# A change to a kernel

A Trainium2 kernel in raw Bass. Each change is traced through the code before it is run; then its result is given, and at the end why.

## The inputs

From the reference program:

~~~python
kernel_name = 'mk_adaln_ffn_d1_seqx_r4_4d2ea3'
~~~

The reference program's inputs, by name, type and shape:

~~~text
x: float32 [8, 256, 512]
cond_2048: float32 [8, 512]
L0_cond_W_emb: float32 [512, 1024]
L0_cond_b_emb: float32 [1024]
L0_cond_g_norm: float32 [512]
L0_cond_W_qkv: float32 [512, 1536]
L0_cond_g_q: float32 [32]
L0_cond_g_k: float32 [32]
L0_cond_W_out: float32 [512, 512]
L0_ffn_w1: float32 [1408, 512]
L0_ffn_w2: float32 [512, 1408]
L0_ffn_w3: float32 [1408, 512]
~~~

## The kernel

This version passes the check below. Parts that the changes do not touch are left out, as marked.

~~~python
from contextlib import ExitStack
import concourse.bass as bass
from concourse import mybir
F32 = mybir.dt.float32
F32R = mybir.dt.float32r
BF16 = mybir.dt.bfloat16
I32 = mybir.dt.int32
ALU = mybir.AluOpType
ACT = mybir.ActivationFunctionType
AX = mybir.AxisListType
P = 128
HEADS = 16
RMS_EPS = 1e-6
QUANT_EPS = 1e-5
MAGIC = 1.5 * 2.0**23
RSQRT_BITS = float(0x5F3759DF)
NEWTON = 13
Y_CHAIN = 6
H_CHAIN = 5
BODY_TEXT = """
    load_x 0 / load_res 0 / modulation 0
    gate_up 0 / gate_up 1 / scores 0 / gate_up 2 / scores 1 / square_x 0 / gate_up 3 / scores 2 / square_x 1
    gate_up 4 / scores 3 / rsqrt_x 0 / rsqrt_x 1 / gate_up 5 / scores 4 / rsqrt_x 2 / rsqrt_x 3
    scores 5 / rsqrt_x 4 / rsqrt_x 5 / round_h 0 / scores 6 / rsqrt_x 6 / rsqrt_x 7 / scores 7 / rsqrt_x 8 / rsqrt_x 9
    scores 8 / rsqrt_x 10 / rsqrt_x 11 / scores 9 / rsqrt_x 12 / norm_x 0 / turn_max 0 / place_max 0
    scores 10 / turn_h 0 / scores 11 / turn_h 1 / scores 12 / turn_h 2 / scores 13 / turn_x 0 / scores 14 / turn_x 1
    scores 15 / out 0 / store 0 / load_res 1 / turn_max 1 / place_max 1
    qkv 0 / qkv 1 / qkv 2 / exp 0 / square_qk 0 / gate_up 6 / exp 1 / gate_up 7 / exp 2
    qkv 3 / exp 3 / qkv 4 / qkv 5 / reduce_qk 0 / square_qk 1 / exp 4 / gate_up 8 / exp 5
    pv 0 / reduce_qk 1 / exp 6 / gate_up 9 / normalise 0 / exp 7 / gate_up 10 / exp 8 / gate_up 11 / exp 9
    qkv 6 / split_o 0 / pv 1 / round_h 1 / qkv 7 / exp 10 / square_qk 2 / qkv 8 / normalise 1 / exp 11
    qkv 9 / reduce_qk 2 / qkv 10 / split_o 1 / exp 12 / qkv 11 / square_qk 3 / pv 2 / exp 13 / turn_h 3
    normalise 2 / exp 14 / turn_h 4 / reduce_qk 3 / rsqrt_qk 0 / exp 15 / rsqrt_qk 1 / turn_h 5 / split_o 2
    rsqrt_qk 2 / pv 3 / rsqrt_qk 3 / rsqrt_qk 4 / normalise 3 / rsqrt_qk 5 / rsqrt_qk 6 / out 1 / store 1
    rsqrt_qk 7 / rsqrt_qk 8 / qkv 12 / rsqrt_qk 9 / rsqrt_qk 10 / qkv 13 / rsqrt_qk 11 / rsqrt_qk 12 / qkv 14
    norm_qk 0 / norm_qk 2 / norm_qk 1 / norm_qk 3 / split_o 3
    proj 0 / proj 1 / proj 2 / turn_qk 0 / stack 0 / proj 3 / round_y 0 / proj 4 / turn_qk 1 / stack 1 / proj 5
    turn_y 0 / round_y 1 / turn_qk 2 / stack 2 / turn_qk 3 / stack 3 / qkv 15 / qkv 16 / turn_y 1 / qkv 17
"""
STAGES = {"A1": "load_x modulation square_x rsqrt_x norm_x turn_x qkv square_qk reduce_qk rsqrt_qk norm_qk turn_qk stack",
          "A2": "scores turn_max place_max exp pv normalise split_o proj round_y turn_y",
          "F": "load_res gate_up round_h turn_h out store"}
STAGE_OF = {name: stage for stage, names in STAGES.items() for name in names.split()}
BODY = [(STAGE_OF[w[0]], w[0], int(w[1]) if len(w) > 1 else 0)
        for w in (item.split() for line in BODY_TEXT.strip().splitlines() for item in line.split("/"))]
def ring(banks, *names):
    return banks, [s for s in BODY if s[1] in names and not (s[1] in ("qkv", "proj") and s[2] % 3)]
RINGS = {
    "scores": ring([0, 1], "scores", "turn_max", "exp"),
    "attention": ring([2, 3], "pv", "proj", "turn_y"),
    "projection": ring([4], "turn_x", "qkv", "turn_qk"),
    "ffn": ring([5, 6, 7], "gate_up", "turn_h", "out"),
}
PREP_USES = ([("P", "turn_cond", 0), ("P", "turn_rows", 0), ("P", "mod", 0), ("P", "mod", 1), ("P", "turn_mod", 0),
              ("P", "total", 0)]
             + [("P", "turn_w", 3 * p + k) for p in range(12) for k in range(3 if p not in (3, 7) else 2)])
BANK, NTH, PER, BASE = {}, {}, {}, {}
for _banks, _uses in RINGS.values():
    for _n, _use in enumerate(_uses):
        BANK[_use], NTH[_use] = _banks[_n % len(_banks)], _n // len(_banks)
    for _b in _banks:
        PER[_b], BASE[_b] = sum(BANK[u] == _b for u in _uses), 0
for _n, _use in enumerate(PREP_USES):
    BANK[_use], NTH[_use] = RINGS["ffn"][0][_n % 3], _n // 3
    BASE[BANK[_use]] += 1
def uses_before(use, i):
    return NTH[use] if use[0] == "P" else BASE[BANK[use]] + i * PER[BANK[use]] + NTH[use]
def wait(engine, semaphore, value):
    if not isinstance(value, int) or value > 0:
        engine.wait_ge(semaphore, value)
def block_ffn(nc, x, cond, w_emb, b_emb, g_norm, w_qkv, g_q, g_k, w_out, w1, w2, w3, out):
    BATCH, TOKENS, D = x.shape
    HID = w1.shape[0]
    HD = D // HEADS
    KC = D // P
    HC = HID // P
    TT = TOKENS // P
    QUADS = P // HD
    SLOTS = 6
    CHUNKS = [(0, 512), (512, 512), (1024, HID - 1024)]
    assert TT == 2 and KC == 4 and HD == 32 and QUADS == 4 and HC == 11
    x_v = x.rearrange("b (t p) d -> b p t d", p=P)
    out_v = out.rearrange("b (t p) d -> b p t d", p=P)
    with ExitStack() as ctx:
        def sb(name, shape, dt=F32):
            return ctx.enter_context(nc.sbuf_tensor(name, shape, dt))
        def sem(name):
            return ctx.enter_context(nc.semaphore(name))
        bank = [ctx.enter_context(nc.psum_tensor(f"bank{b}", [P, 512], F32)) for b in range(8)]
        full = [sem(f"full{b}") for b in range(8)]
        empty = [sem(f"empty{b}") for b in range(8)]
        ident = sb("ident", [P, P])
        ones = sb("ones", [P, P])
        magic_col = sb("magic_col", [P, 1])
# ... lines 95 to 109 left out
        gqk = sb("gqk", [P, 1])
# ... lines 111 to 125 left out
        split_hi = sb("split_hi", [P, 2, 2, TOKENS], F32R)
        split_lo = sb("split_lo", [P, 2, 2, TOKENS], F32R)
        q_stack = sb("q_stack", [P, HEADS, TOKENS], F32R)
        k_stack = sb("k_stack", [P, HEADS, TOKENS], F32R)
        neg_max = sb("neg_max", [P, TT, HEADS])
        max_rows = sb("max_rows", [HEADS // 2, 2, TOKENS], F32R)
        probs = sb("probs", [P, SLOTS, TT, TOKENS])
        o_f = sb("o_f", [P, 2, TOKENS])
        o_hi = sb("o_hi", [P, KC, TOKENS], F32R)
        o_lo = sb("o_lo", [P, KC, TOKENS], F32R)
# ... lines 136 to 142 left out
        ffn_buf = sb("ffn_buf", [P, 6, 512])
        h_max = sb("h_max", [P, TT])
        h_rec = sb("h_rec", [P, TT])
        h_kap = sb("h_kap", [P, TT])
        h_out = sb("h_out", [P, TT])
        h_t = sb("h_t", [P, HC, P], BF16)
        h_f = ffn_buf[:, 0:3, :].rearrange("p a n -> p (a n)")[:, 0:HID]
        tanh = ffn_buf[:, 3:5, :]
        x_res = ffn_buf[:, 5, :]
# ... lines 152 to 154 left out
        probs_flat = probs[:, :, :, :].rearrange("p h t n -> p (h t n)")
        emb = [(probs_flat[:, 0:KC * D].rearrange("p (c n) -> p c n", n=D), 0, 0, KC),
# ... lines 157 to 169 left out
        qk_chain, qk_normed, split_hi_ready = sem("qk_chain"), sem("qk_normed"), sem("split_hi_ready")
        stack_loaded = [sem(f"stack_loaded{n}") for n in range(4)]
# ... lines 172 to 175 left out
        res_loaded, stored = sem("res_loaded"), sem("stored")
        block = ctx.enter_context(nc.Block())
        def filled(use, i):
            return full[BANK[use]], uses_before(use, i) + 1
        def emptied(use, i):
            return empty[BANK[use]], uses_before(use, i)
        def drained(use, i):
            return empty[BANK[use]], uses_before(use, i) + 1
        w1_v = w1.rearrange("(c p) d -> p c d", p=P)
        w3_v = w3.rearrange("(c p) d -> p c d", p=P)
        PIECES = 2 * KC + 24
        FIRST_ABS, FIRST_TERNARY = 2 * KC, 2 * KC + 12
        def ffn_piece(p):
            k, c = divmod(p, 4)
            if k < 2:
                lo, hi = 3 * c, min(3 * c + 3, HC)
                return (w1_v, w3_v)[k][:, lo:hi, :], (hi - lo) * D, k, range(lo, hi)
            return w2[c * P:(c + 1) * P, :], HID, 2, range(c, c + 1)
        def turned(p):
            return [u for u in PREP_USES if u[1] == "turn_w" and u[2] // 3 == p]
        def piece_number(name, k):
            return {"w_qkv": 0, "w_out": KC, "w_abs": FIRST_ABS, "ternary": FIRST_TERNARY}[name] + k
        def landed(n):
            return stage_loaded[n % 2], 16 * (n // 2 + 1)
        def merged(steps, extra):
            mixed, n = [], 0
            for k, s in enumerate(steps):
                mixed.append(s)
                while n < len(extra) and n * len(steps) <= k * len(extra):
                    mixed.append(extra[n])
                    n += 1
            return mixed + extra[n:]
        a1_only = [s for s in BODY if s[0] == "A1"]
        at = a1_only.index(("A1", "turn_x", 0))
        PHASES_BEFORE = [
# ... lines 211 to 213 left out
            (0, merged([s for s in BODY if s[0] != "F"], [("P", "ternary", p) for p in range(12)])),
            (1, BODY)]
        PHASES_AFTER = [(BATCH - 1, [s for s in BODY if s[0] != "A1"]), (BATCH, [s for s in BODY if s[0] == "F"])]
        AHEAD = {"A1": 1, "A2": 0, "F": -1}
        def run(engine, step):
            for i, steps in PHASES_BEFORE:
                for stage, name, k in steps:
                    step(name, k, 0 if stage == "P" else i + AHEAD[stage])
            with engine.Fori(2, BATCH - 1) as i:
                for stage, name, k in BODY:
                    step(name, k, i + AHEAD[stage])
            for i, steps in PHASES_AFTER:
                for stage, name, k in steps:
                    step(name, k, i + AHEAD[stage])
        @block.sync
        def _(sp):
            def load_piece(n):
                if n >= 2:
                    m = n - 2
                    if m < FIRST_ABS:
                        sp.wait_ge(w_lo_ready, m + 1)
                    elif m < FIRST_TERNARY:
                        sp.wait_ge(abs_summed, m - FIRST_ABS + 1)
                    else:
                        for use in turned(m - FIRST_TERNARY):
                            sp.wait_ge(*filled(use, 0))
                if n < KC:
                    src, width = w_qkv[n * P:(n + 1) * P, :], 3 * D
                elif n < 2 * KC:
                    src, width = w_out[(n - KC) * P:(n - KC + 1) * P, :], D
                else:
                    src, width = ffn_piece((n - 2 * KC) % 12)[:2]
                dst = landing[n % 2][:, 0:width]
                if len(src.shape) == 3:
                    dst = dst.rearrange("p (c d) -> p c d", d=D)
                sp.dma_start(dst, src).then_inc(stage_loaded[n % 2], 16)
            def address_next():
                sp.wait_ge(rows_loaded, 48)
            def step(name, k, b):
                if name == "vectors":
                    sp.dma_start(cond_sb[:, :], cond).then_inc(rows_loaded, 16)
                    sp.dma_start(rows[0:2 * KC, :], b_emb.rearrange("(c p) -> c p", p=P)).then_inc(rows_loaded, 16)
                    sp.dma_start(rows[2 * KC:3 * KC, :], g_norm.rearrange("(c p) -> c p", p=P))\
                      .then_inc(rows_loaded, 16)
                elif name == "load_x":
                    wait(sp, *filled(("A1", "turn_qk", 3), b - 1))
                    address_next()
                    sp.dma_start(x_in[:, :, :], x_v[b]).then_inc(x_loaded, 16)
                    if isinstance(b, int) and b == 0:
                        emb_v = w_emb.rearrange("(c p) n -> p c n", p=P)
                        for dst, n, lo, hi in emb:
                            sp.dma_start(dst, emb_v[:, lo:hi, n * D:(n + 1) * D]).then_inc(emb_loaded, 16)
                        load_piece(0)
                        load_piece(1)
                        for r in range(QUADS):
                            for col, src in ((gq_col, g_q), (gk_col, g_k)):
                                sp.dma_start(col[HD * r:HD * r + HD, :], src.rearrange("(d a) -> d a", a=1))\
                                  .then_inc(gqk_loaded, 16)
                elif name in ("w_qkv", "w_out", "w_abs", "ternary"):
                    if piece_number(name, k) + 2 < PIECES:
                        load_piece(piece_number(name, k) + 2)
                elif name == "load_res":
                    wait(sp, stored, 16 * (2 * b + k))
                    address_next()
                    sp.dma_start(x_res, x_v[b][:, k, :]).then_inc(res_loaded, 16)
                elif name == "place_max":
                    sp.wait_ge(*drained(("A2", "turn_max", k), b))
                    sp.dma_start(q_stack[3 * HD:3 * HD + 1, 8 * k:8 * k + 8, :].bitcast(F32),
                                 max_rows[:, k, :].bitcast(F32)).then_inc(max_placed[k], 16)
                elif name == "store":
                    sp.wait_ge(*drained(("F", "out", k), b))
                    address_next()
                    sp.dma_start(out_v[b][:, k, :], x_res).then_inc(stored, 16)
                elif name == "stack":
                    half, is_k = divmod(k, 2)
                    stack = k_stack if is_k else q_stack
                    sp.wait_ge(split_hi_ready, 4 * b + k + 1)
                    for row, src in ((0, split_hi), ((1 if is_k else 2), split_hi), ((2 if is_k else 1), split_lo)):
                        if src is split_lo:
                            sp.wait_ge(*drained(("A1", "turn_qk", k), b))
                        for r in range(QUADS):
                            sp.dma_start(stack[HD * row:HD * row + HD, 8 * half + r:8 * half + r + 5:4, :].bitcast(F32),
                                         src[HD * r:HD * r + HD, is_k, :, :].bitcast(F32))\
                              .then_inc(stack_loaded[k], 16)
            run(sp, step)
            sp.wait_ge(stored, 16 * TT * BATCH)
        STACK_DMAS = 16 * 3 * QUADS
        @block.gpsimd
        def _(pool):
            def step(name, k, b):
                if name == "vectors":
                    pool.memset(ident[:, :], 0.0).then_inc(ident_made, 1)
                    pool.wait_ge(ident_made, 1)
                    pool.affine_select(out=ident[:, :], in_=ident[:, :], compare_op=ALU.not_equal, fill=1.0,
                                       base=0, pattern=[[-1, P]], channel_multiplier=1).then_inc(ident_made, 1)
                elif name == "turn_x":
                    pool.wait_ge(x_hi_ready, 2 * b + k + 1)
                    wait(pool, *filled(("A1", "qkv", 15), b - 1))
                    pool.tensor_tensor(x_lo[:, 2 * k:2 * k + 2, :].rearrange("p c n -> p (c n)"), scratch[:, k, :],
                                       x_hi[:, 2 * k:2 * k + 2, :].rearrange("p c n -> p (c n)").bitcast(F32),
                                       ALU.subtract).then_inc(x_lo_ready, 1)
                elif name == "square_qk":
                    t, part = divmod(k, 2)
                    pool.wait_ge(*drained(("A1", "qkv", 3 * k), b))
                    if k < 2:
                        pool.wait_ge(x_lo_ready, 2 * b + 2)
                    else:
                        pool.wait_ge(qk_reduced, 4 * b + k - 1)
                    pool.tensor_tensor(scratch[:, k % 2, :], qk[:, t, part, :], qk[:, t, part, :], ALU.mult)\
                        .then_inc(qk_squared, 1)
                elif name == "norm_qk":
                    t, part = divmod(k, 2)
                    pool.wait_ge(qk_chain, NEWTON * (b + 1))
                    v = qk[:, t, part, :].rearrange("p (h d) -> p h d", d=HD)
                    r = nt_qk[:, 3, HEADS * k:HEADS * k + HEADS].unsqueeze(2).to_broadcast([P, HEADS, HD])
                    pool.tensor_tensor(v, v, r, ALU.mult).then_inc(qk_normed, 1)
                elif name == "split_o":
                    pool.wait_ge(o_hi_ready, 4 * b + k + 1)
                    wait(pool, *filled(("A2", "proj", 3), b - 1))
                    pool.tensor_tensor(o_lo[:, k, :], o_f[:, k % 2, :], o_hi[:, k, :].bitcast(F32), ALU.subtract)\
                        .then_inc(o_lo_ready, 1)
            run(pool, step)
        @block.scalar
        def _(act):
            def step(name, k, b):
# ... lines 339 to 389 left out
                elif name == "qkv" and k % 3 == 2:
# ... lines 391 to 393 left out
                    if n < 4:
                        wait(act, *filled(("A1", "turn_qk", 3), b - 1))
                        act.copy(qk[:, n // 2, n % 2, :], bank[BANK[use]][:, :]).then_inc(empty[BANK[use]], 1)
                    else:
                        wait(act, *filled(("A2", "pv", 2), b - 1))
                        wait(act, *filled(("A2", "pv", 3), b - 1))
                        act.copy(v_sb[:, n - 4, :], bank[BANK[use]][:, :]).then_inc(empty[BANK[use]], 1)
                elif name == "turn_qk":
                    use, is_k = ("A1", "turn_qk", k), k % 2
                    act.wait_ge(*filled(use, b))
                    if k >= 2:
                        act.wait_ge(stack_loaded[k - 2], STACK_DMAS * (b + 1))
                    else:
                        wait(act, stack_loaded[k + 2], STACK_DMAS * b)
                    dst = split_hi[:, is_k, :, :].rearrange("p c n -> p (c n)")
                    if is_k:
                        act.copy(dst, bank[BANK[use]][:, :]).then_inc(split_hi_ready, 1)
                    else:
                        if isinstance(b, int) and b == 0:
                            act.wait_ge(gqk_ready, 1)
                        act.activation(dst, bank[BANK[use]][:, :], ACT.Copy, scale=gqk[:, 0:1])\
                           .then_inc(split_hi_ready, 1)
                elif name == "turn_max":
                    use = ("A2", "turn_max", k)
# ... lines 418 to 434 left out
                elif name == "round_y":
                    use = ("A2", "proj", 3 * k)
                    act.wait_ge(y_chain, Y_CHAIN * (2 * b + k) + 4)
                    wait(act, *(filled(("A2", "turn_y", 0), b) if k else filled(("A2", "turn_y", 1), b - 1)))
                    act.activation(y_f[:, :], bank[BANK[use]][:, :], ACT.Identity, bias=magic_col[:, 0:1],
                                   scale=y_scale[:, k:k + 1]).then_inc(empty[BANK[use]], 1)
                elif name == "turn_y":
                    use = ("A2", "turn_y", k)
                    act.wait_ge(*filled(use, b))
                    wait(act, *filled(("F", "gate_up", 6 * k + 4), b - 1))
                    wait(act, *filled(("F", "gate_up", 6 * k + 5), b - 1))
                    act.activation(y_t[:, :, k * P:(k + 1) * P],
# ... lines 447 to 457 left out
                elif name == "round_h":
                    act.wait_ge(h_chain, H_CHAIN * (2 * b + k) + 4)
                    act.activation(h_f, h_f, ACT.Identity, bias=magic_col[:, 0:1], scale=h_kap[:, k:k + 1])\
# ... lines 461 to 471 left out
        def _(pe):
            def split_product(dst, part, parts, start_of):
                a, w = parts
                for c in range(KC):
                    ins = pe.matmul(dst, a(c), w(c), start=(part == 0 and c == 0), stop=(part == 2 and c == KC - 1))
                return ins
            def step(name, k, b):
# ... lines 479 to 554 left out
                elif name == "turn_qk":
# ... lines 556 to 558 left out
                    pe.wait_ge(qk_normed, 4 * b + 2 + 2 * is_k)
# ... lines 560 to 565 left out
                elif name == "scores":
                    use = ("A2", "scores", k)
                    if k % 8 == 0:
                        for n in (k // 4, k // 4 + 1):
                            pe.wait_ge(stack_loaded[n], STACK_DMAS * (b + 1))
# ... lines 571 to 625 left out
                elif name == "turn_y":
                    use = ("A2", "turn_y", k)
                    pe.wait_ge(*drained(("A2", "proj", 3 * k), b))
                    wait(pe, *emptied(use, b))
                    for c in range(KC):
                        ins = pe.transpose(bank[BANK[use]][:, c * P:(c + 1) * P], y_f[:, c * P:(c + 1) * P], ident[:, :])
                    ins.then_inc(full[BANK[use]], 1)
                elif name == "gate_up":
# ... lines 634 to 636 left out
                    if m == 0:
                        pe.wait_ge(*drained(("A2", "turn_y", t), b))
# ... lines 639 to 645 left out
                elif name == "turn_h":
# ... lines 647 to 649 left out
                    for c in range(4 * q, min(4 * q + 4, HC)):
                        ins = pe.transpose(bank[BANK[use]][:, (c - 4 * q) * P:(c - 4 * q + 1) * P],
                                           h_f[:, c * P:(c + 1) * P], ident[:, :])
# ... lines 653 to 663 left out
        def _(dve):
# ... lines 665 to 684 left out
            def step(name, k, b):
# ... lines 686 to 766 left out
                elif name == "turn_qk":
                    use, is_k = ("A1", "turn_qk", k), k % 2
                    dve.wait_ge(*filled(use, b))
                    dve.wait_ge(split_hi_ready, 4 * b + k + 1)
                    dst = split_lo[:, is_k, :, :].rearrange("p c n -> p (c n)")
                    hi = split_hi[:, is_k, :, :].rearrange("p c n -> p (c n)").bitcast(F32)
                    if is_k:
                        ins = dve.tensor_tensor(dst, bank[BANK[use]][:, :], hi, ALU.subtract)
                    else:
                        ins = dve.scalar_tensor_tensor(out=dst, in0=bank[BANK[use]][:, :], scalar=gqk[:, 0:1], in1=hi,
# ... lines 777 to 800 left out
                    dve.tensor_reduce(y_max[:, col], bank[BANK["A2", "proj", 3 * t]][:, :], AX.X, ALU.max,
                                      apply_absolute_value=True).then_inc(y_chain, 1)
# ... lines 803 to 812 left out
                elif name == "gate_up" and k % 2 == 1:
# ... lines 814 to 820 left out
                    dve.wait_ge(*filled(up, b))
                    dve.wait_ge(*drained(gate, b))
                    if m % 3 == 0:
                        for q in range(3):
                            wait(dve, *(filled(("F", "turn_h", q), b) if m else filled(("F", "turn_h", 3 + q), b - 1)))
                    dve.tensor_tensor(h_f[:, lo:lo + width], th, bank[BANK[up]][:, 0:width], ALU.mult)\
                       .then_inc(empty[BANK[up]], 1)
                elif name == "round_h":
                    base = H_CHAIN * (2 * b + k)
                    col = slice(k, k + 1)
                    for c in (1, 3, 5):
                        dve.wait_ge(*drained(("F", "gate_up", 6 * k + c), b))
                    dve.tensor_reduce(h_max[:, col], h_f, AX.X, ALU.max,
                                      apply_absolute_value=True).then_inc(h_chain, 1)
                    dve.wait_ge(h_chain, base + 1)
                    dve.tensor_scalar(h_max[:, col], h_max[:, col], y_gu[:, col], QUANT_EPS, ALU.mult, ALU.max)\
# ... lines 837 to 844 left out
                elif name == "out":
                    use = ("F", "out", k)
                    dve.wait_ge(*filled(use, b))
                    dve.wait_ge(res_loaded, 16 * (2 * b + k + 1))
                    dve.wait_ge(h_chain, H_CHAIN * (2 * b + k + 1))
                    dve.scalar_tensor_tensor(out=x_res, in0=bank[BANK[use]][:, :], scalar=h_out[:, k:k + 1],
                                             in1=x_res, op0=ALU.mult, op1=ALU.add)\
# ... lines 852 to 857 left out
_INS = ["x", "cond_2048", "L0_cond_W_emb", "L0_cond_b_emb", "L0_cond_g_norm", "L0_cond_W_qkv", "L0_cond_g_q",
        "L0_cond_g_k", "L0_cond_W_out", "L0_ffn_w1", "L0_ffn_w2", "L0_ffn_w3"]
def kernel(**inputs):
# ... lines 861 to 866 left out
    for name in _INS:
        a = _np.ascontiguousarray(inputs[name])
        arrays[f"in_{name}"] = a
        aps[name] = nc.dram_tensor(f"in_{name}", a.shape, _mybir.dt.from_np(a.dtype), kind="ExternalInput").ap()
    out = nc.dram_tensor("out_0", inputs["x"].shape, _mybir.dt.float32, kind="ExternalOutput").ap()
# ... lines 872 to 877 left out
~~~

## The check

Each version is built for the chip and then run in the instruction-level simulator with its race detector on. The run must end, and the outputs must be finite and agree with the reference within bounds. A version can fail by a data race, a semaphore race, a deadlock, NaN or inf, wrong values, a read of memory that it has not written, or a refusal by the build. The simulator fills memory that was never written with NaN and refuses most reads of bytes that still belong to an earlier tile.

## Change 1, to the kernel above

~~~diff
--- before.py
+++ after.py
@@ -18,53 +18,50 @@
 Y_CHAIN = 6
 H_CHAIN = 5
 BODY_TEXT = """
-    load_x 0 / load_res 0 / modulation 0
-    gate_up 0 / gate_up 1 / scores 0 / gate_up 2 / scores 1 / square_x 0 / gate_up 3 / scores 2 / square_x 1
-    gate_up 4 / scores 3 / rsqrt_x 0 / rsqrt_x 1 / gate_up 5 / scores 4 / rsqrt_x 2 / rsqrt_x 3
-    scores 5 / rsqrt_x 4 / rsqrt_x 5 / round_h 0 / scores 6 / rsqrt_x 6 / rsqrt_x 7 / scores 7 / rsqrt_x 8 / rsqrt_x 9
-    scores 8 / rsqrt_x 10 / rsqrt_x 11 / scores 9 / rsqrt_x 12 / norm_x 0 / turn_max 0 / place_max 0
-    scores 10 / turn_h 0 / scores 11 / turn_h 1 / scores 12 / turn_h 2 / scores 13 / turn_x 0 / scores 14 / turn_x 1
-    scores 15 / out 0 / store 0 / load_res 1 / turn_max 1 / place_max 1
-    qkv 0 / qkv 1 / qkv 2 / exp 0 / square_qk 0 / gate_up 6 / exp 1 / gate_up 7 / exp 2
-    qkv 3 / exp 3 / qkv 4 / qkv 5 / reduce_qk 0 / square_qk 1 / exp 4 / gate_up 8 / exp 5
-    pv 0 / reduce_qk 1 / exp 6 / gate_up 9 / normalise 0 / exp 7 / gate_up 10 / exp 8 / gate_up 11 / exp 9
-    qkv 6 / split_o 0 / pv 1 / round_h 1 / qkv 7 / exp 10 / square_qk 2 / qkv 8 / normalise 1 / exp 11
-    qkv 9 / reduce_qk 2 / qkv 10 / split_o 1 / exp 12 / qkv 11 / square_qk 3 / pv 2 / exp 13 / turn_h 3
-    normalise 2 / exp 14 / turn_h 4 / reduce_qk 3 / rsqrt_qk 0 / exp 15 / rsqrt_qk 1 / turn_h 5 / split_o 2
-    rsqrt_qk 2 / pv 3 / rsqrt_qk 3 / rsqrt_qk 4 / normalise 3 / rsqrt_qk 5 / rsqrt_qk 6 / out 1 / store 1
-    rsqrt_qk 7 / rsqrt_qk 8 / qkv 12 / rsqrt_qk 9 / rsqrt_qk 10 / qkv 13 / rsqrt_qk 11 / rsqrt_qk 12 / qkv 14
-    norm_qk 0 / norm_qk 2 / norm_qk 1 / norm_qk 3 / split_o 3
-    proj 0 / proj 1 / proj 2 / turn_qk 0 / stack 0 / proj 3 / round_y 0 / proj 4 / turn_qk 1 / stack 1 / proj 5
-    turn_y 0 / round_y 1 / turn_qk 2 / stack 2 / turn_qk 3 / stack 3 / qkv 15 / qkv 16 / turn_y 1 / qkv 17
+    load_x 0 / stack 0 / load_res 0 / load_res 1 / modulation 0
+    gate_up 0 / gate_up 1 / gate_up 2 / gate_up 3 / turn_y 1 / square_x 0 / square_x 1 / rsqrt_x 0 / rsqrt_x 1
+    gate_up 4 / rsqrt_x 2 / rsqrt_x 3 / gate_up 5 / rsqrt_x 4 / rsqrt_x 5
+    gate_up 6 / rsqrt_x 6 / round_h 0 / gate_up 7 / rsqrt_x 7 / rsqrt_x 8 / gate_up 8 / rsqrt_x 9 / gate_up 9 / rsqrt_x 10
+    turn_h 0 / gate_up 10 / rsqrt_x 11 / turn_h 1 / gate_up 11 / rsqrt_x 12 / norm_x 0 / turn_h 2
+    scores 0 / out 0 / store 0 / turn_x 0 / scores 1 / turn_x 1 / round_h 1
+    scores 2 / qkv 0 / scores 3 / qkv 1 / scores 4 / qkv 2 / scores 5 / turn_h 3 / turn_h 4 / scores 6 / turn_h 5
+    scores 7 / square_qk 0 / turn_max 0 / place_max 0 / out 1 / store 1 / scores 8 / qkv 3 / scores 9 / qkv 4
+    scores 10 / qkv 5 / exp 0 / scores 11 / square_qk 1 / qkv 6 / exp 1 / scores 12 / reduce_qk 0 / qkv 7 / exp 2
+    scores 13 / qkv 8 / exp 3 / scores 14 / square_qk 2 / reduce_qk 1 / qkv 9 / exp 4 / scores 15
+    turn_max 1 / place_max 1 / exp 5 / qkv 10 / pv 0 / reduce_qk 2 / exp 6 / normalise 0 / qkv 11 / exp 7 / square_qk 3
+    exp 8 / exp 9 / pv 1 / split_o 0 / exp 10 / reduce_qk 3 / rsqrt_qk 0 / qkv 12 / rsqrt_qk 1 / exp 11 / rsqrt_qk 2
+    normalise 1 / rsqrt_qk 3 / exp 12 / pv 2 / split_o 1 / rsqrt_qk 4 / exp 13 / rsqrt_qk 5 / normalise 2 / rsqrt_qk 6
+    qkv 13 / exp 14 / rsqrt_qk 7 / rsqrt_qk 8 / exp 15 / rsqrt_qk 9 / rsqrt_qk 10 / pv 3 / split_o 2
+    rsqrt_qk 11 / rsqrt_qk 12 / normalise 3 / qkv 14 / norm_qk 0 / norm_qk 2 / split_o 3 / norm_qk 1 / norm_qk 3
+    turn_qk 0 / proj 0 / proj 1 / proj 2 / turn_qk 2 / round_y 0 / proj 3 / proj 4 / turn_qk 1 / proj 5
+    turn_qk 3 / turn_y 0 / qkv 15 / round_y 1 / qkv 16 / qkv 17
 """
-STAGES = {"A1": "load_x modulation square_x rsqrt_x norm_x turn_x qkv square_qk reduce_qk rsqrt_qk norm_qk turn_qk stack",
+STAGES = {"A1": "load_x modulation square_x rsqrt_x norm_x turn_x qkv square_qk reduce_qk rsqrt_qk norm_qk turn_qk",
+          "S": "stack",
           "A2": "scores turn_max place_max exp pv normalise split_o proj round_y turn_y",
           "F": "load_res gate_up round_h turn_h out store"}
+AHEAD = {"A1": 1, "S": 0, "A2": 0, "F": -1, "Y": -1, "P": 0}
 STAGE_OF = {name: stage for stage, names in STAGES.items() for name in names.split()}
-BODY = [(STAGE_OF[w[0]], w[0], int(w[1]) if len(w) > 1 else 0)
-        for w in (item.split() for line in BODY_TEXT.strip().splitlines() for item in line.split("/"))]
-def ring(banks, *names):
-    return banks, [s for s in BODY if s[1] in names and not (s[1] in ("qkv", "proj") and s[2] % 3)]
-RINGS = {
-    "scores": ring([0, 1], "scores", "turn_max", "exp"),
-    "attention": ring([2, 3], "pv", "proj", "turn_y"),
-    "projection": ring([4], "turn_x", "qkv", "turn_qk"),
-    "ffn": ring([5, 6, 7], "gate_up", "turn_h", "out"),
-}
-PREP_USES = ([("P", "turn_cond", 0), ("P", "turn_rows", 0), ("P", "mod", 0), ("P", "mod", 1), ("P", "turn_mod", 0),
-              ("P", "total", 0)]
-             + [("P", "turn_w", 3 * p + k) for p in range(12) for k in range(3 if p not in (3, 7) else 2)])
-BANK, NTH, PER, BASE = {}, {}, {}, {}
-for _banks, _uses in RINGS.values():
-    for _n, _use in enumerate(_uses):
-        BANK[_use], NTH[_use] = _banks[_n % len(_banks)], _n // len(_banks)
-    for _b in _banks:
-        PER[_b], BASE[_b] = sum(BANK[u] == _b for u in _uses), 0
-for _n, _use in enumerate(PREP_USES):
-    BANK[_use], NTH[_use] = RINGS["ffn"][0][_n % 3], _n // 3
-    BASE[BANK[_use]] += 1
-def uses_before(use, i):
-    return NTH[use] if use[0] == "P" else BASE[BANK[use]] + i * PER[BANK[use]] + NTH[use]
+STAGE_OF["turn_y 1"] = "Y"
+BODY = [(STAGE_OF.get(item.strip(), STAGE_OF[item.split()[0]]), item.split()[0], int(item.split()[1]))
+        for line in BODY_TEXT.strip().splitlines() for item in line.split("/")]
+TURNED_W = [3 * p + k for p in range(12) for k in range(3 if p not in (3, 7) else 2)]
+BANKS = {"scores": [0, 1], "turn_max": [0, 1], "exp": [5, 6], "pv": [2, 7], "proj": [2, 7], "turn_y": [7, 2],
+         "turn_x": [4, 3], "qkv": [4, 3], "turn_qk": [4, 3],
+         "gate_up": [5, 6, 7, 2, 3], "turn_h": [7, 2, 5], "out": [6, 5]}
+SETUP_BANKS = [5, 6]
+SETUP_USES = ([("P", "turn_cond", 0), ("P", "turn_rows", 0), ("P", "mod", 0), ("P", "mod", 1), ("P", "turn_mod", 0)],
+              [("P", "total", 0)], [("P", "turn_w", n) for n in TURNED_W])
+def is_use(step):
+    return step[1] in BANKS and not (step[1] in ("qkv", "proj") and step[2] % 3)
+BANK = {}
+for _name, _banks in BANKS.items():
+    for _n, _use in enumerate(u for u in BODY if u[1] == _name and is_use(u)):
+        BANK[_use] = _banks[_n % len(_banks)]
+for _n, _use in enumerate(u for uses in SETUP_USES for u in uses):
+    BANK[_use] = SETUP_BANKS[_n % len(SETUP_BANKS)]
+QK_TURNS = [k for _, name, k in BODY if name == "turn_qk"]
+PER = [sum(BANK[u] == b for u in BODY if is_use(u)) for b in range(8)]
 def wait(engine, semaphore, value):
     if not isinstance(value, int) or value > 0:
         engine.wait_ge(semaphore, value)
@@ -76,7 +73,7 @@
     HC = HID // P
     TT = TOKENS // P
     QUADS = P // HD
-    SLOTS = 6
+    SLOTS = 8
     CHUNKS = [(0, 512), (512, 512), (1024, HID - 1024)]
     assert TT == 2 and KC == 4 and HD == 32 and QUADS == 4 and HC == 11
     x_v = x.rearrange("b (t p) d -> b p t d", p=P)
@@ -123,16 +120,16 @@
         ss_qk = sb("ss_qk", [P, TT * 2 * HEADS])
         nt_qk = sb("nt_qk", [P, 4, TT * 2 * HEADS])
         v_sb = sb("v_sb", [P, TT, D])
-        split_hi = sb("split_hi", [P, 2, 2, TOKENS], F32R)
-        split_lo = sb("split_lo", [P, 2, 2, TOKENS], F32R)
-        q_stack = sb("q_stack", [P, HEADS, TOKENS], F32R)
-        k_stack = sb("k_stack", [P, HEADS, TOKENS], F32R)
+        stacks = sb("stacks", [P, 2, HEADS, TOKENS], F32R)
         neg_max = sb("neg_max", [P, TT, HEADS])
         max_rows = sb("max_rows", [HEADS // 2, 2, TOKENS], F32R)
+        with nc.sbuf_tensor("split", [P, 2 * KC, 2, TOKENS], F32R) as split:
+            pass
         probs = sb("probs", [P, SLOTS, TT, TOKENS])
         o_f = sb("o_f", [P, 2, TOKENS])
-        o_hi = sb("o_hi", [P, KC, TOKENS], F32R)
-        o_lo = sb("o_lo", [P, KC, TOKENS], F32R)
+        with nc.sbuf_tensor("h_second", [P, HID], F32) as h_second:
+            pass
+        o_parts = sb("o_parts", [P, 2, KC, TOKENS], F32R)
         y_max = sb("y_max", [P, TT])
         y_rec = sb("y_rec", [P, TT])
         y_scale = sb("y_scale", [P, TT])
@@ -140,15 +137,19 @@
         y_gu = sb("y_gu", [P, TT])
         y_f = sb("y_f", [P, D])
         y_t = sb("y_t", [P, KC, TOKENS], BF16)
-        ffn_buf = sb("ffn_buf", [P, 6, 512])
+        ffn_buf = sb("ffn_buf", [P, 7, 512])
         h_max = sb("h_max", [P, TT])
         h_rec = sb("h_rec", [P, TT])
         h_kap = sb("h_kap", [P, TT])
         h_out = sb("h_out", [P, TT])
         h_t = sb("h_t", [P, HC, P], BF16)
-        h_f = ffn_buf[:, 0:3, :].rearrange("p a n -> p (a n)")[:, 0:HID]
+        both = stacks[:, :, :, :].rearrange("p s h n -> p (s h) n")
+        q_stack, k_stack = stacks[:, 0, :, :], stacks[:, 1, :, :]
+        o_hi, o_lo = o_parts[:, 0, :, :], o_parts[:, 1, :, :]
+        h_f = [ffn_buf[:, 0:3, :].rearrange("p a n -> p (a n)")[:, 0:HID],
+               h_second[:, :]]
         tanh = ffn_buf[:, 3:5, :]
-        x_res = ffn_buf[:, 5, :]
+        x_res = ffn_buf[:, 5:7, :]
         landing = [ffn_buf[:, 3 * n:3 * n + 3, :].rearrange("p a n -> p (a n)") for n in range(2)]
         qk_flat = qk[:, :, :, :].rearrange("p t a d -> p (t a d)")
         x_in = qk_flat[:, 0:TT * D].rearrange("p (t d) -> p t d", t=TT)
@@ -168,12 +169,13 @@
         mod_picked, x_hi_ready, x_lo_ready = sem("mod_picked"), sem("x_hi_ready"), sem("x_lo_ready")
         qk_squared, qk_reduced = sem("qk_squared"), sem("qk_reduced")
         qk_chain, qk_normed, split_hi_ready = sem("qk_chain"), sem("qk_normed"), sem("split_hi_ready")
-        stack_loaded = [sem(f"stack_loaded{n}") for n in range(4)]
+        stack_loaded = sem("stack_loaded")
         max_placed = [sem(f"max_placed{n}") for n in range(2)]
         den_inverted, o_hi_ready, o_lo_ready = sem("den_inverted"), sem("o_hi_ready"), sem("o_lo_ready")
         y_chain, tanh_ready = sem("y_chain"), sem("tanh_ready")
         h_chain, h_rounded = sem("h_chain"), sem("h_rounded")
-        res_loaded, stored = sem("res_loaded"), sem("stored")
+        res_loaded = [sem(f"res_loaded{t}") for t in range(TT)]
+        stored = [sem(f"stored{t}") for t in range(TT)]
         block = ctx.enter_context(nc.Block())
         def filled(use, i):
             return full[BANK[use]], uses_before(use, i) + 1
@@ -192,11 +194,15 @@
                 return (w1_v, w3_v)[k][:, lo:hi, :], (hi - lo) * D, k, range(lo, hi)
             return w2[c * P:(c + 1) * P, :], HID, 2, range(c, c + 1)
         def turned(p):
-            return [u for u in PREP_USES if u[1] == "turn_w" and u[2] // 3 == p]
+            return [u for u in SETUP_USES[2] if u[2] // 3 == p]
         def piece_number(name, k):
             return {"w_qkv": 0, "w_out": KC, "w_abs": FIRST_ABS, "ternary": FIRST_TERNARY}[name] + k
         def landed(n):
             return stage_loaded[n % 2], 16 * (n // 2 + 1)
+        def split_part(k, low):
+            half, is_k = divmod(k, 2)
+            c = KC * is_k + 2 * half
+            return split[:, c:c + 2, is_k if low else 1 - is_k, :]
         def merged(steps, extra):
             mixed, n = [], 0
             for k, s in enumerate(steps):
@@ -205,21 +211,39 @@
                     mixed.append(extra[n])
                     n += 1
             return mixed + extra[n:]
-        a1_only = [s for s in BODY if s[0] == "A1"]
+        def active(i):
+            return [s for s in BODY if 0 <= i + AHEAD[s[0]] < BATCH]
+        a1_only = active(-1)
         at = a1_only.index(("A1", "turn_x", 0))
         PHASES_BEFORE = [
             (-1, [("P", "vectors", 0)] + a1_only[:at] + [("P", "w_qkv", c) for c in range(KC)]
              + merged(a1_only[at:], [("P", "w_out", c) for c in range(KC)]
                       + [("P", "w_abs", p) for p in range(12)] + [("P", "sums", 0)])),
-            (0, merged([s for s in BODY if s[0] != "F"], [("P", "ternary", p) for p in range(12)])),
+            (0, merged(active(0), [("P", "ternary", p) for p in range(12)])),
             (1, BODY)]
-        PHASES_AFTER = [(BATCH - 1, [s for s in BODY if s[0] != "A1"]), (BATCH, [s for s in BODY if s[0] == "F"])]
-        AHEAD = {"A1": 1, "A2": 0, "F": -1}
+        LOOP = range(2, BATCH - 1)
+        PHASES_AFTER = [(BATCH - 1, active(BATCH - 1)), (BATCH, active(BATCH))]
+        place, used = {}, [0] * 8
+        for i, steps in PHASES_BEFORE + [(i, BODY) for i in LOOP] + PHASES_AFTER:
+            for s in steps:
+                if s[0] == "P":
+                    uses = {"vectors": SETUP_USES[0], "sums": SETUP_USES[1]}.get(s[1], [])
+                    if s[1] == "ternary":
+                        uses = turned(s[2])
+                else:
+                    uses = [s] if is_use(s) else []
+                for use in uses:
+                    place[use, 0 if s[0] == "P" else i + AHEAD[s[0]]] = used[BANK[use]]
+                    used[BANK[use]] += 1
+        def uses_before(use, b):
+            if isinstance(b, int):
+                return place.get((use, b), -1)
+            return b * PER[BANK[use]] + (place[use, 2] - 2 * PER[BANK[use]])
         def run(engine, step):
             for i, steps in PHASES_BEFORE:
                 for stage, name, k in steps:
                     step(name, k, 0 if stage == "P" else i + AHEAD[stage])
-            with engine.Fori(2, BATCH - 1) as i:
+            with engine.Fori(LOOP.start, LOOP.stop) as i:
                 for stage, name, k in BODY:
                     step(name, k, i + AHEAD[stage])
             for i, steps in PHASES_AFTER:
@@ -256,7 +280,7 @@
                     sp.dma_start(rows[2 * KC:3 * KC, :], g_norm.rearrange("(c p) -> c p", p=P))\
                       .then_inc(rows_loaded, 16)
                 elif name == "load_x":
-                    wait(sp, *filled(("A1", "turn_qk", 3), b - 1))
+                    wait(sp, *filled(("A1", "turn_qk", QK_TURNS[-1]), b - 1))
                     address_next()
                     sp.dma_start(x_in[:, :, :], x_v[b]).then_inc(x_loaded, 16)
                     if isinstance(b, int) and b == 0:
@@ -273,9 +297,9 @@
                     if piece_number(name, k) + 2 < PIECES:
                         load_piece(piece_number(name, k) + 2)
                 elif name == "load_res":
-                    wait(sp, stored, 16 * (2 * b + k))
+                    wait(sp, stored[k], 16 * b)
                     address_next()
-                    sp.dma_start(x_res, x_v[b][:, k, :]).then_inc(res_loaded, 16)
+                    sp.dma_start(x_res[:, k, :], x_v[b][:, k, :]).then_inc(res_loaded[k], 16)
                 elif name == "place_max":
                     sp.wait_ge(*drained(("A2", "turn_max", k), b))
                     sp.dma_start(q_stack[3 * HD:3 * HD + 1, 8 * k:8 * k + 8, :].bitcast(F32),
@@ -283,21 +307,22 @@
                 elif name == "store":
                     sp.wait_ge(*drained(("F", "out", k), b))
                     address_next()
-                    sp.dma_start(out_v[b][:, k, :], x_res).then_inc(stored, 16)
+                    sp.dma_start(out_v[b][:, k, :], x_res[:, k, :]).then_inc(stored[k], 16)
                 elif name == "stack":
-                    half, is_k = divmod(k, 2)
-                    stack = k_stack if is_k else q_stack
-                    sp.wait_ge(split_hi_ready, 4 * b + k + 1)
-                    for row, src in ((0, split_hi), ((1 if is_k else 2), split_hi), ((2 if is_k else 1), split_lo)):
-                        if src is split_lo:
-                            sp.wait_ge(*drained(("A1", "turn_qk", k), b))
-                        for r in range(QUADS):
-                            sp.dma_start(stack[HD * row:HD * row + HD, 8 * half + r:8 * half + r + 5:4, :].bitcast(F32),
-                                         src[HD * r:HD * r + HD, is_k, :, :].bitcast(F32))\
-                              .then_inc(stack_loaded[k], 16)
+                    sp.wait_ge(*drained(("A1", "turn_qk", QK_TURNS[-1]), b))
+                    for r in range(QUADS):
+                        rows_of = slice(HD * r, HD * r + HD)
+                        for which, part in ((0, 1), (1, 0)):
+                            sp.dma_start(stacks[0:HD, which, r::QUADS, :].bitcast(F32),
+                                         split[rows_of, KC * which:KC * which + KC, part, :].bitcast(F32))\
+                              .then_inc(stack_loaded, 16)
+                        for row in (1, 2):
+                            sp.dma_start(both[HD * row:HD * row + HD, r::QUADS, :].bitcast(F32),
+                                         split[rows_of, :, row - 1, :].bitcast(F32)).then_inc(stack_loaded, 16)
             run(sp, step)
-            sp.wait_ge(stored, 16 * TT * BATCH)
-        STACK_DMAS = 16 * 3 * QUADS
+            for t in range(TT):
+                sp.wait_ge(stored[t], 16 * BATCH)
+        STACK_DMAS = 16 * 4 * QUADS
         @block.gpsimd
         def _(pool):
             def step(name, k, b):
@@ -392,7 +417,7 @@
                     use = ("A1", "qkv", 3 * n)
                     act.wait_ge(*filled(use, b))
                     if n < 4:
-                        wait(act, *filled(("A1", "turn_qk", 3), b - 1))
+                        wait(act, *filled(("A1", "turn_qk", QK_TURNS[-1]), b - 1))
                         act.copy(qk[:, n // 2, n % 2, :], bank[BANK[use]][:, :]).then_inc(empty[BANK[use]], 1)
                     else:
                         wait(act, *filled(("A2", "pv", 2), b - 1))
@@ -401,17 +426,15 @@
                 elif name == "turn_qk":
                     use, is_k = ("A1", "turn_qk", k), k % 2
                     act.wait_ge(*filled(use, b))
-                    if k >= 2:
-                        act.wait_ge(stack_loaded[k - 2], STACK_DMAS * (b + 1))
-                    else:
-                        wait(act, stack_loaded[k + 2], STACK_DMAS * b)
-                    dst = split_hi[:, is_k, :, :].rearrange("p c n -> p (c n)")
+                    wait(act, stack_loaded, STACK_DMAS * b)
+                    dst = split_part(k, low=False)
+                    src = bank[BANK[use]][:, :].rearrange("p (c n) -> p c n", n=TOKENS)
                     if is_k:
-                        act.copy(dst, bank[BANK[use]][:, :]).then_inc(split_hi_ready, 1)
+                        act.copy(dst, src).then_inc(split_hi_ready, 1)
                     else:
                         if isinstance(b, int) and b == 0:
                             act.wait_ge(gqk_ready, 1)
-                        act.activation(dst, bank[BANK[use]][:, :], ACT.Copy, scale=gqk[:, 0:1])\
+                        act.activation(dst, src, ACT.Copy, scale=gqk[:, 0:1])\
                            .then_inc(split_hi_ready, 1)
                 elif name == "turn_max":
                     use = ("A2", "turn_max", k)
@@ -435,11 +458,11 @@
                 elif name == "round_y":
                     use = ("A2", "proj", 3 * k)
                     act.wait_ge(y_chain, Y_CHAIN * (2 * b + k) + 4)
-                    wait(act, *(filled(("A2", "turn_y", 0), b) if k else filled(("A2", "turn_y", 1), b - 1)))
+                    wait(act, *(filled(("A2", "turn_y", 0), b) if k else filled(("Y", "turn_y", 1), b - 1)))
                     act.activation(y_f[:, :], bank[BANK[use]][:, :], ACT.Identity, bias=magic_col[:, 0:1],
                                    scale=y_scale[:, k:k + 1]).then_inc(empty[BANK[use]], 1)
                 elif name == "turn_y":
-                    use = ("A2", "turn_y", k)
+                    use = ("Y" if k else "A2", "turn_y", k)
                     act.wait_ge(*filled(use, b))
                     wait(act, *filled(("F", "gate_up", 6 * k + 4), b - 1))
                     wait(act, *filled(("F", "gate_up", 6 * k + 5), b - 1))
@@ -457,7 +480,7 @@
                                    scale=y_g[:, m // 3:m // 3 + 1]).then_inc(tanh_ready, 1)
                 elif name == "round_h":
                     act.wait_ge(h_chain, H_CHAIN * (2 * b + k) + 4)
-                    act.activation(h_f, h_f, ACT.Identity, bias=magic_col[:, 0:1], scale=h_kap[:, k:k + 1])\
+                    act.activation(h_f[k], h_f[k], ACT.Identity, bias=magic_col[:, 0:1], scale=h_kap[:, k:k + 1])\
                        .then_inc(h_rounded, 1)
                 elif name == "turn_h":
                     use, (t, q) = ("F", "turn_h", k), divmod(k, 3)
@@ -556,7 +579,7 @@
                     use = ("A1", "turn_qk", k)
                     half, is_k = divmod(k, 2)
                     wait(pe, *emptied(use, b))
-                    pe.wait_ge(qk_normed, 4 * b + 2 + 2 * is_k)
+                    pe.wait_ge(qk_normed, 4 * b + (4 if is_k else 2))
                     for c in range(2):
                         for t in range(TT):
                             at_ = c * TOKENS + t * P
@@ -565,9 +588,8 @@
                     ins.then_inc(full[BANK[use]], 1)
                 elif name == "scores":
                     use = ("A2", "scores", k)
-                    if k % 8 == 0:
-                        for n in (k // 4, k // 4 + 1):
-                            pe.wait_ge(stack_loaded[n], STACK_DMAS * (b + 1))
+                    if k == 0:
+                        pe.wait_ge(stack_loaded, STACK_DMAS * (b + 1))
                     wait(pe, *emptied(use, b))
                     for t in range(TT):
                         ins = pe.matmul(bank[BANK[use]][:, t * TOKENS:(t + 1) * TOKENS],
@@ -624,7 +646,7 @@
                     if part == 2:
                         ins.then_inc(full[BANK[use]], 1)
                 elif name == "turn_y":
-                    use = ("A2", "turn_y", k)
+                    use = ("Y" if k else "A2", "turn_y", k)
                     pe.wait_ge(*drained(("A2", "proj", 3 * k), b))
                     wait(pe, *emptied(use, b))
                     for c in range(KC):
@@ -635,7 +657,7 @@
                     lo, width = CHUNKS[m // 2]
                     w = w3t if m % 2 else w1t
                     if m == 0:
-                        pe.wait_ge(*drained(("A2", "turn_y", t), b))
+                        pe.wait_ge(*drained(("Y" if t else "A2", "turn_y", t), b))
                         if isinstance(b, int) and b == 0 and t == 0:
                             pe.wait_ge(*drained(turned(11)[-1], 0))
                     wait(pe, *emptied(use, b))
@@ -649,7 +671,7 @@
                     wait(pe, *emptied(use, b))
                     for c in range(4 * q, min(4 * q + 4, HC)):
                         ins = pe.transpose(bank[BANK[use]][:, (c - 4 * q) * P:(c - 4 * q + 1) * P],
-                                           h_f[:, c * P:(c + 1) * P], ident[:, :])
+                                           h_f[t][:, c * P:(c + 1) * P], ident[:, :])
                     ins.then_inc(full[BANK[use]], 1)
                 elif name == "out":
                     use = ("F", "out", k)
@@ -767,13 +789,14 @@
                 elif name == "turn_qk":
                     use, is_k = ("A1", "turn_qk", k), k % 2
                     dve.wait_ge(*filled(use, b))
-                    dve.wait_ge(split_hi_ready, 4 * b + k + 1)
-                    dst = split_lo[:, is_k, :, :].rearrange("p c n -> p (c n)")
-                    hi = split_hi[:, is_k, :, :].rearrange("p c n -> p (c n)").bitcast(F32)
+                    dve.wait_ge(split_hi_ready, 4 * b + QK_TURNS.index(k) + 1)
+                    dst = split_part(k, low=True)
+                    hi = split_part(k, low=False).bitcast(F32)
+                    src = bank[BANK[use]][:, :].rearrange("p (c n) -> p c n", n=TOKENS)
                     if is_k:
-                        ins = dve.tensor_tensor(dst, bank[BANK[use]][:, :], hi, ALU.subtract)
+                        ins = dve.tensor_tensor(dst, src, hi, ALU.subtract)
                     else:
-                        ins = dve.scalar_tensor_tensor(out=dst, in0=bank[BANK[use]][:, :], scalar=gqk[:, 0:1], in1=hi,
+                        ins = dve.scalar_tensor_tensor(out=dst, in0=src, scalar=gqk[:, 0:1], in1=hi,
                                                        op0=ALU.mult, op1=ALU.subtract)
                     ins.then_inc(empty[BANK[use]], 1)
                 elif name == "scores":
@@ -820,17 +843,16 @@
                                              op0=ALU.add, op1=ALU.mult).then_inc(empty[BANK[gate]], 1)
                     dve.wait_ge(*filled(up, b))
                     dve.wait_ge(*drained(gate, b))
-                    if m % 3 == 0:
-                        for q in range(3):
-                            wait(dve, *(filled(("F", "turn_h", q), b) if m else filled(("F", "turn_h", 3 + q), b - 1)))
-                    dve.tensor_tensor(h_f[:, lo:lo + width], th, bank[BANK[up]][:, 0:width], ALU.mult)\
+                    if m == 0:
+                        wait(dve, *filled(("F", "turn_h", 2), b - 1))
+                    dve.tensor_tensor(h_f[m // 3][:, lo:lo + width], th, bank[BANK[up]][:, 0:width], ALU.mult)\
                        .then_inc(empty[BANK[up]], 1)
                 elif name == "round_h":
                     base = H_CHAIN * (2 * b + k)
                     col = slice(k, k + 1)
                     for c in (1, 3, 5):
                         dve.wait_ge(*drained(("F", "gate_up", 6 * k + c), b))
-                    dve.tensor_reduce(h_max[:, col], h_f, AX.X, ALU.max,
+                    dve.tensor_reduce(h_max[:, col], h_f[k], AX.X, ALU.max,
                                       apply_absolute_value=True).then_inc(h_chain, 1)
                     dve.wait_ge(h_chain, base + 1)
                     dve.tensor_scalar(h_max[:, col], h_max[:, col], y_gu[:, col], QUANT_EPS, ALU.mult, ALU.max)\
@@ -845,10 +867,10 @@
                 elif name == "out":
                     use = ("F", "out", k)
                     dve.wait_ge(*filled(use, b))
-                    dve.wait_ge(res_loaded, 16 * (2 * b + k + 1))
+                    dve.wait_ge(res_loaded[k], 16 * (b + 1))
                     dve.wait_ge(h_chain, H_CHAIN * (2 * b + k + 1))
-                    dve.scalar_tensor_tensor(out=x_res, in0=bank[BANK[use]][:, :], scalar=h_out[:, k:k + 1],
-                                             in1=x_res, op0=ALU.mult, op1=ALU.add)\
+                    dve.scalar_tensor_tensor(out=x_res[:, k, :], in0=bank[BANK[use]][:, :], scalar=h_out[:, k:k + 1],
+                                             in1=x_res[:, k, :], op0=ALU.mult, op1=ALU.add)\
                        .then_inc(empty[BANK[use]], 1)
             dve.memset(magic_col[:, :], MAGIC).then_inc(const_made, 1)
             dve.memset(unmagic_col[:, :], -MAGIC).then_inc(const_made, 1)
~~~

### Trace

1. Hunks in order.
 - `BODY_TEXT` is reordered. `stack` becomes stage S (offset 0), `turn_y 1` becomes stage Y (offset -1), and PSUM banks come from a per-name `BANKS` map.
 - `SLOTS` goes from 6 to 8.
 - `stacks`, `split`, `h_second` and `o_parts` replace the separate tensors. `split` and `h_second` are released at once. `ffn_buf` grows to 7 rows.
 - `stack_loaded` becomes one semaphore; `res_loaded` and `stored` become one per token tile.
 - `uses_before` is computed from a walk of the schedule.
 - Sixteen stack DMAs per batch replace 48.
 - ACT, PE and DVE `turn_qk`, the `scores` wait, the Y keys, `h_f[t]` and `x_res[:, k, :]` follow.

2. Space. `split_hi` and `split_lo` release 4096 + 4096 B per partition. `probs` grows by 4096 and `ffn_buf` by 2048. `stacks` and `o_parts` equal the pairs they replace, so the total shrinks by 2048 B. HID is 11*128 = 1408, so `h_second` is 5632 B and lies inside `o_parts` (8192 B). `split` is 8*2*256*4 = 16384 B, exactly `probs` with eight slots. Both overlays are therefore bounded, and their lifetimes need checking.

3. Do the register counts match the walk? The loop uses `b * PER + (place[use, 2] - 2 * PER)`. With U the count before phase 1, an A1 use of b=2 sits in i=1 at U+pos, A2 of b=2 in i=2 at U+PER+pos, and F or Y of b=2 in i=3 at U+2*PER+pos. At i=2, F b=1 gives U+PER+pos, which is right, and F b-1=0 gives U+pos, which matches phase 1. If i=3 were already the phase without A1, only bank 3 would be shared with F, and `gate_up 4` and `gate_up 9` precede every A1 use of bank 3, so pos is unchanged. Negative batches return -1, and `filled` then gives 0, which `wait` skips.

4. Banks, a steady trip. `gate_up` 0..11 take 5,6,7,2,3,5,6,7,2,3,5,6. In BODY order `turn_y 1` is enumerated first, so it gets bank 7 and `turn_y 0` gets bank 2. `turn_y 1` follows `gate_up 2` on bank 7; that gate is drained by DVE at `gate_up 3`, which is listed earlier. `turn_h` 0,1,2 use 7,2,5 after pairs 6/7, 8/9 and 10/11, all listed before them. `pv` takes 2,7 after `turn_h 4` and `turn_h 3`; `exp` takes 5,6 after `out 1`.
 `turn_qk` runs 0,2,1,3 on 4,3,4,3, after `qkv 14` drained bank 4 and `qkv 11` drained bank 3. Is an accumulation split by another use of its bank? `proj 3..5` hold bank 7 with only `turn_qk 1` on bank 4 between; `qkv 12..14` hold bank 4 with only uses of other banks between. The Trainium skill limits a start flag's clearing to its own bank, so these sums survive.

5. Forward waits, since each engine follows BODY. `round_y 0` waits for Y `turn_y 1` of b-1, early in the same trip. `gate_up 6` waits for Y `turn_y 1`, listed before. `square_qk 2` waits for one reduction, and `reduce_qk 0` precedes it; `square_qk 3` follows `reduce_qk 1`. `qkv 14`'s copy waits for `pv 3`, listed before. `stack` waits on the previous trip's turns. `exp 8` reuses slot 0 after `pv 0`, `exp 12` slot 4 after `pv 1`. No cycle appears among the printed waits.

6. Stack contents. `split_part` puts q high at index 1, q low at 0, k high at 0, k low at 1. Row 0 takes (q,1),(k,0): both high. Row 1 takes index 0: q low, k high. Row 2 takes index 1: q high, k low. These are the earlier three pairs. Heads `r::4` are r, r+4, r+8, r+12, matching chunk 2*half+c; in `both`, entry 16s+r+4j pairs with split chunk 4s+j. Shapes [32,4,256] and [32,8,256] agree. Four DMAs for each of four r give 16, times 16 = 256 = `16 * 4 * QUADS`.

7. Could `split` collide with `probs`? ACT `turn_qk` writes after `act.wait_ge(*filled(use, b))`. PE issues `turn_qk 0` after `pv 3`, and the Trainium skill says matmuls complete in program order, so the probabilities have been read. The other way, `exp` writes `probs` in the next trip; its bank is filled by PE after `scores 0`, behind `pe.wait_ge(stack_loaded, STACK_DMAS * (b + 1))`, so all 16 DMAs have read `split`. Rewriting `split` for batch b waits for 256*b, the stacks of 0..b-1. The set-up copy of `w_emb` in `probs` is consumed by set-up matmuls; those lines are left out, but PE runs them ahead of `turn_qk`.

8. Does `stack` read all four turns? It waits only for `drained` of `QK_TURNS[-1]` = 3, on bank 3. Turn 2 shares that semaphore; turns 0 and 1 increment `empty[4]`. Their DVE writes precede turn 3's on one queue, which the Trainium skill calls strict FIFO. That statement is about queue order, and the skill's VectorE page warns that a same-engine read-after-write without a semaphore is unsafe; here the reader is a DMA behind the last instruction's completion increment. The ACT highs are covered by DVE's `split_hi_ready` wait, 4b+4. This is the thinnest link, and no fault follows from it.

9. Could stack writes overtake PE reads of `stacks`? Turn 3 on PE follows `exp 15` of the trip before, so those matmuls are complete. `place_max` touches only partition 96, outside rows 0..95.

10. `h_second` against `o_parts`. DVE writes `h_f[1]` at `gate_up 7` after `filled(up, b)`; PE reaches it after `proj 5` of the previous trip, and after `turn_h 5` of the previous batch. That replaces the removed `m % 3` wait. `split_o 0` writes `o_hi` after `pv 0`, which PE issues after `turn_h 5`. The pool's reads of `o_hi` end before `proj 2`. For `h_f[0]`, `filled(("F", "turn_h", 2), b - 1)` names its last reader.

11. `x_res[:, 0]` is row 5, inside `landing[1]`. First `load_res` is in i=1, behind SP's waits on turn 3 of b=1. Ternary piece 11 is merged at 11/12 of phase 0, and turn 3 is sixth from the end, so PE has read that landing. `stored[k]` at 16*b protects later reloads, `res_loaded[k]` at 16*(b+1) the addition, and the last waits cover both tiles.

12. `y_t` and `y_f`. ACT writes tile 1 after `gate_up` 10 and 11 of b-1. `y_f` is rewritten by `round_y 0` after Y `turn_y 1` of b-1 was filled. The shift to the next trip also activates Y at i=BATCH, so the last batch is finished.

13. Parts of `kernel`, set-up, `newton` and `step` are left out, so hidden aliases there cannot be judged. Printed counts, overlays and orders all close. The riskiest new access is the stack DMAs' read of `split` over `probs`, closed by `pe.wait_ge(stack_loaded, ...)` and by ACT's `STACK_DMAS * b`. The forecast is a pass, with the single-turn drain wait as the remaining doubt.

Verdict before the run: it passes the check (chance of passing: 80 in 100).

### Result

The version passed the check.

## Why change 1 passed

A near version deadlocked:

~~~text
DeadlockException: Deadlock detected!
simulate(): machine quiescent with 29 timeline(s) still parked — deadlock:
  core 0 I-173: parked on SemWait { wait: SyncWait { sync_type: semaphore, id: 103, ant_name: Some("full3"), wait_mode: sem_ge_imm, wait_value: Some(11), wait_reg: None }, receive_overhead_ns: 0 }
  core 0 I-2143: parked on SemWait { wait: SyncWait { sync_type: semaphore, id: 115, ant_name: Some("empty7"), wait_mode: sem_ge_imm, wait_value: Some(15), wait_reg: None }, receive_overhead_ns: 29 }
[cut]
~~~

From that version to this one (the hunks that bear on the fault; 13 others are left out):

~~~diff
--- before.py
+++ after.py
@@ -47,8 +47,8 @@
         for line in BODY_TEXT.strip().splitlines() for item in line.split("/")]
 TURNED_W = [3 * p + k for p in range(12) for k in range(3 if p not in (3, 7) else 2)]
-BANKS = {"scores": [0, 1], "turn_max": [0, 1], "exp": [5, 6], "pv": [2, 7], "proj": [2, 7], "turn_y": [2, 7],
+BANKS = {"scores": [0, 1], "turn_max": [0, 1], "exp": [5, 6], "pv": [2, 7], "proj": [2, 7], "turn_y": [7, 2],
          "turn_x": [4, 3], "qkv": [4, 3], "turn_qk": [4, 3],
          "gate_up": [5, 6, 7, 2, 3], "turn_h": [7, 2, 5], "out": [6, 5]}
-SETUP_BANKS = [5, 6, 7]
+SETUP_BANKS = [5, 6]
 SETUP_USES = ([("P", "turn_cond", 0), ("P", "turn_rows", 0), ("P", "mod", 0), ("P", "mod", 1), ("P", "turn_mod", 0)],
               [("P", "total", 0)], [("P", "turn_w", n) for n in TURNED_W])
~~~

The place where this most easily breaks is phase 0, where `merged` mixes the set-up pieces into the body. `active(0)` has 125 steps, so piece 11 goes in after step index 115 (the first k with 11·125 ≤ 12k), which is `proj 3`. `proj 4` and `proj 5` still have to run.

In the near version, `SETUP_BANKS = [5, 6, 7]` gives the last three set-up uses banks 6, 7 and 5, so `turn_w` 34 takes bank 7, where the `proj 3` to `proj 5` sum is open. Fifteen uses precede it there: `mod` 0, `total`, ten `turn_w`, `pv 1`, `pv 3` and `proj 3`. That is the printed wait on `empty7` for 15. Only `round_y 1` can drain `proj 3`, after `proj 5`, which follows on the same PE queue.

The eleventh use of bank 3 is `turn_qk 3` of b=1, also behind that point, which matches `full3` ≥ 11. The message names no engine, so the pairing rests on these counts.

`SETUP_BANKS = [5, 6]` prevents it: set-up then shares banks only with single-step `exp` uses in phase 0, never with `proj`. The deciding rule, that a bank is reused only after `empty`, comes from the code.

The other printed line removes a second cycle. With `"turn_y": [2, 7]` and the step order printed here, `turn_y 1` is enumerated first, so `turn_y 0` takes bank 7. It would wait there for `round_y 1` to drain `proj 3`, while `round_y 1` waits for `turn_y 0` to be filled. The near version does not reach this, since PE stops at `turn_w` 34 first. `[7, 2]` puts `turn_y 0` on bank 2, which `round_y 0` drains.

On a chip. No chip run of this version is shown, and a pass in the simulator leaves that open.

The trace in hindsight. The forecast was right. 

Step 4 asked the deciding question, whether another use splits an open sum, but answered it for a steady trip: "with only `turn_qk 1` on bank 4 between". In phase 0, piece 11's `turn_w` uses also fall between `proj 3` and `proj 4`, on banks 6, 5 and 6. Step 5's "No cycle appears" did not place them. So the pass was reached without closing the riskiest spot, although step 11 located piece 11 at 11/12 of the phase.

Steps 7 and 13 leaned on left-out set-up lines. The pass settles the doubt in step 8 for the simulator only. Step 10 rightly showed what replaces the removed `m % 3` wait.

To carry over. When bank assignments change and set-up steps are merged into a body phase, place each merged use by index and check that none takes a bank whose multi-step accumulation is still open on the same PE queue.
